# A change to a kernel

A Trainium2 kernel in Tile for eight cores. Each change is traced through the code before it is run; then its result is given, and at the end why.

## The inputs

From the reference program:

~~~python
kernel_name = 'mk_recurrent_d1_jaxref_r4_28ca3b'
~~~

The reference program's inputs, by name, type and shape, before any split over the cores:

~~~text
L0_attn_input_tensor: bfloat16 [2, 4096, 256]
L0_attn_Wx: bfloat16 [512, 256]
L0_attn_Wz: bfloat16 [512, 256]
L0_attn_conv_w: bfloat16 [512, 1, 4]
L0_attn_conv_b: bfloat16 [512]
L0_attn_Wb: bfloat16 [512, 512]
L0_attn_Wc: bfloat16 [512, 512]
L0_attn_Wdt: bfloat16 [8, 512]
L0_attn_b_dt: bfloat16 [8]
L0_attn_log_a: bfloat16 [8]
L0_attn_d_param: bfloat16 [8]
L0_attn_gn_w: bfloat16 [512]
L0_attn_gn_b: bfloat16 [512]
L0_attn_Wout: bfloat16 [256, 512]
L0_ffn_Wr: bfloat16 [256, 8]
L0_ffn_br: bfloat16 [8]
L0_ffn_W_up: bfloat16 [4, 256, 682]
L0_ffn_b_up: bfloat16 [4, 682]
L0_ffn_W_down: bfloat16 [8, 682, 256]
L0_ffn_b_down: bfloat16 [8, 256]
~~~

## The kernel

This version passes the check below.

~~~python
import ml_dtypes
import numpy as np
import concourse.bass as bass
from concourse import mybir
BF = mybir.dt.bfloat16
F32 = mybir.dt.float32
I32 = mybir.dt.int32
ALU = mybir.AluOpType
ACT = mybir.ActivationFunctionType
AX = mybir.AxisListType.X
ET = mybir.EngineType
R = 8
T = 1024
C = 8
D = 256
F = 682
NG = 4
E = 8
CAP = 64
KTOP = 1024
GROUPS = [list(range(8))]
FT = [(i * 128, min(128, F - i * 128)) for i in range(6)]
def input_shard_spec():
    return {}
def _consts():
    k = np.arange(128)
    ident = np.eye(128)
    tri = (k[:, None] <= k[None, :])
    strict = (k[:, None] > k[None, :])
    ones = np.ones((128, 128))
    blk = (k[:, None] // 64 == k[None, :] // 64)
    iota = np.broadcast_to(k[None, :], (128, 128))
    return np.concatenate([ident, tri, strict, ones, blk, iota], axis=1).astype(ml_dtypes.bfloat16)
def _flags():
    out = np.zeros((8, 16), np.float32)
    for r in range(8):
        out[r, 0] = float(r % 4 != 0)
        for q in range(8):
            out[r, 1 + q] = float(q // 4 == r // 4)
        for q in range(3):
            out[r, 9 + q] = float(q < r % 4)
    return out
def kernel(tc, ins, outs):
    nc = tc.nc
    ins = {k: a[:] for k, a in ins.items()}
    out = outs[0][:]
    v, s, g, pe = nc.vector, nc.scalar, nc.gpsimd, nc.tensor
    x = ins["L0_attn_input_tensor"].rearrange("b l d -> (b l) d")
    cst_d = nc.inline_tensor(_consts(), name="kconsts")
    flg_d = nc.inline_tensor(_flags(), name="kflags")
    pid = nc.sync.partition_id()
    pidv = nc.vector.partition_id()
    with (
        tc.sbuf_pool(name="w", bufs=1) as W,
        tc.sbuf_pool(name="t2", bufs=2) as P2,
        tc.psum_pool(name="pb", bufs=2) as PB,
        tc.psum_pool(name="pm", bufs=3) as PM,
        tc.psum_pool(name="pq", bufs=1) as PQ,
        tc.manual_schedule(engines={ET.PE, ET.Activation, ET.DVE}),
    ):
        def big(dt=F32):
            return PB.tile([128, 1024], dt, name="big", tag="big")
        def md(shape, dt=F32):
            return PM.tile(shape, dt, name="md", tag="md")
        def bc(ap, shape):
            return ap.to_broadcast(shape)
        xt = W.tile([128, C, D], BF, name="xt")
        xh = W.tile([3, D], BF, name="xh")
        cst = W.tile([128, 6, 128], BF, name="cst")
        flg = W.tile([128, 16], F32, name="flg")
        s.preload_act_table_set("natural_log_exp_and_others")
        for i in range(4):
            nc.sync.dma_start(out=xt[:, 2 * i:2 * i + 2],
                              in_=x[bass.ds(pid * T + 256 * i, 256), :].rearrange("(c p) d -> p c d", p=128))
        nc.scalar.dma_start(out=cst[:], in_=cst_d[:, :].rearrange("p (a b) -> p a b", a=6))
        ident, tri, strict, ones, blk, iota = (cst[:, i, :] for i in range(6))
        def loadw(name, t, p, q):
            w = W.tile([128, t, p], BF, name=name, tag=name)
            q.dma_start(out=w[:], in_=ins["L0_attn_" + name].rearrange("(t p) d -> p t d", p=128))
            return w
        wr = W.tile([128, 2, 8], BF, name="wr")
        nc.scalar.dma_start(out=wr[:], in_=ins["L0_ffn_Wr"].rearrange("(t p) e -> p t e", p=128))
        def brd(key, n):
            t = W.tile([128, n], BF, name="b_" + key)
            nc.sync.dma_start(out=t[:], in_=ins[key].unsqueeze(0).to_broadcast([128, n]))
            return t
        Wx = loadw("Wx", 4, 256, nc.scalar)
        nc.sync.dma_start(out=xh[:], in_=x[bass.ds(((pid + 7) % 8) * T + (T - 3), 3), :])
        nc.sync.dma_start(out=flg[:], in_=flg_d[bass.ds(pid, 1), :].to_broadcast([128, 16]))
        br_b = brd("L0_ffn_br", 8)
        cw = W.tile([128, 4, 4], BF, name="cw")
        nc.sync.dma_start(out=cw[:], in_=ins["L0_attn_conv_w"].rearrange("(t p) o k -> p t (o k)", p=128))
        vec = W.tile([12, 128], BF, name="vec")
        for i, key in enumerate(("conv_b", "gn_w", "gn_b")):
            nc.sync.dma_start(out=vec[4 * i:4 * i + 4, :], in_=ins["L0_attn_" + key].rearrange("(t p) -> t p", p=128))
        Wb = loadw("Wb", 4, 512, nc.sync)
        Wc = loadw("Wc", 4, 512, nc.sync)
        Wdt = W.tile([8, 512], BF, name="Wdt")
        nc.sync.dma_start(out=Wdt[:], in_=ins["L0_attn_Wdt"])
        bdt_b = brd("L0_attn_b_dt", 8)
        la_b = brd("L0_attn_log_a", 8)
        dp_b = brd("L0_attn_d_param", 8)
        Wz = loadw("Wz", 4, 256, nc.sync)
        Wo = W.tile([128, 2, 512], BF, name="Wo")
        nc.sync.dma_start(out=Wo[:], in_=ins["L0_attn_Wout"].rearrange("(t p) d -> p t d", p=128))
        bup = W.tile([4, F], BF, name="bup")
        nc.sync.dma_start(out=bup[:], in_=ins["L0_ffn_b_up"])
        Wu = W.tile([128, NG, 2, F], BF, name="Wu")
        for gi in range(NG):
            nc.sync.dma_start(out=Wu[:, gi], in_=ins["L0_ffn_W_up"][gi].rearrange("(t p) f -> p t f", p=128))
        Wd = W.tile([128, NG, 6, 2, D], BF, name="Wd", tag="Wd")
        for e in range(E):
            src = ins["L0_ffn_W_down"][e]
            nc.sync.dma_start(out=Wd[:, e // 2, 0:5, e % 2, :], in_=src[0:640].rearrange("(t p) d -> p t d", p=128))
            nc.sync.dma_start(out=Wd[0:42, e // 2, 5, e % 2, :], in_=src[640:682])
        nc.sync.dma_start(out=Wd[42:43, :, 5], in_=ins["L0_ffn_b_down"].rearrange("(g a) d -> g a d", a=2).unsqueeze(0))
        eps = W.tile([128, 1], F32, name="eps")
        v.memset(eps[:], 1e-5)
        def rsqrt(dst, var):
            s.activation(out=dst, in_=var, func=ACT.Ln, bias=eps[0:dst.shape[0], :])
            s.activation(out=dst, in_=dst, func=ACT.Exp, scale=-0.5)
        st = W.tile([128, C, 6], F32, name="st")
        mv = W.tile([128, C, 2], F32, name="mv")
        rstd = W.tile([128, C], F32, name="rstd")
        xn = W.tile([128, C, D], BF, name="xn")
        xT = W.tile([128, 2, T], BF, name="xT", tag="xT")
        xnT = W.tile([128, 2, T + 3], BF, name="xnT")
        pk = [big(BF), big(BF)]
        for c in range(C):
            for k in range(2):
                pe.transpose(pk[k][:, c * 128:(c + 1) * 128], xt[:, c, k * 128:(k + 1) * 128], ident)
            v.bn_stats(out=st[:, c], in_=xt[:, c])
            v.bn_aggr(out=mv[:, c], in_=st[:, c])
        for k in range(2):
            s.copy(out=xT[:, k], in_=pk[k][:])
        rsqrt(rstd[:], mv[:, :, 1])
        sth = W.tile([3, 6], F32, name="sth")
        mvh = W.tile([3, 2], F32, name="mvh")
        rsh = W.tile([3, 1], F32, name="rsh")
        xnh = W.tile([3, D], BF, name="xnh")
        v.bn_stats(out=sth[:], in_=xh[:])
        v.bn_aggr(out=mvh[:], in_=sth[:])
        rsqrt(rsh[:], mvh[:, 1:2])
        pr = md([128, C, 8])
        for c in range(C):
            for k in range(2):
                pe.matmul(pr[:, c], lhsT=xT[:, k, c * 128:(c + 1) * 128], rhs=wr[:, k], start=k == 0, stop=k == 1)
        pcs = md([128, 8])
        for k in range(2):
            pe.matmul(pcs[:], lhsT=ones, rhs=wr[:, k], start=k == 0, stop=k == 1)
        csum = W.tile([128, 8], F32, name="csum")
        v.tensor_copy(out=csum[:], in_=pcs[:])
        lg = W.tile([128, C, 8], F32, name="lg")
        lt = W.tile([128, C, 8], F32, name="lt")
        v.tensor_tensor(out=lt[:], in0=bc(mv[:, :, 0:1], [128, C, 8]), in1=bc(csum[:].unsqueeze(1), [128, C, 8]), op=ALU.mult)
        v.tensor_tensor(out=lg[:], in0=pr[:], in1=lt[:], op=ALU.subtract)
        v.tensor_tensor(out=lg[:], in0=lg[:], in1=bc(rstd[:].unsqueeze(2), [128, C, 8]), op=ALU.mult)
        v.tensor_tensor(out=lg[:], in0=lg[:], in1=bc(br_b[:].unsqueeze(1), [128, C, 8]), op=ALU.add)
        mx = W.tile([128, C], F32, name="mx")
        v.tensor_reduce(out=mx[:], in_=lg[:], axis=AX, op=ALU.max)
        v.tensor_tensor(out=lg[:], in0=lg[:], in1=bc(mx[:].unsqueeze(2), [128, C, 8]), op=ALU.subtract)
        s.activation(out=lg[:], in_=lg[:], func=ACT.Exp)
        sx = W.tile([128, C], F32, name="sx")
        for c in range(C):
            v.tensor_scalar(out=xn[:, c], in0=xt[:, c], scalar1=mv[:, c, 0:1], scalar2=rstd[:, c:c + 1],
                            op0=ALU.subtract, op1=ALU.mult)
        v.tensor_reduce(out=sx[:], in_=lg[:], axis=AX, op=ALU.add)
        v.reciprocal(out=sx[:], in_=sx[:])
        sc = W.tile([128, E, C], F32, name="sc")
        v.tensor_tensor(out=sc[:], in0=lg[:].rearrange("p c e -> p e c"),
                        in1=bc(sx[:].unsqueeze(1), [128, E, C]), op=ALU.mult)
        rs = W.tile([128, R, C], F32, name="rs")
        with tc.collective(replica_groups=GROUPS, shared_outs=[rs[:]], sems=1, stream="a") as cc:
            n = cc.remote_dma_broadcast_einops(rs[:], sc[:], remote_sem=cc.sems[0], rearrange="R p S f -> S p R f")
            cc.wait_inc(cc.sems[0], n, acquire=[rs[:]])
        v.tensor_scalar(out=rsh[:], in0=rsh[:], scalar1=flg[0:3, 0:1], scalar2=None, op0=ALU.mult)
        v.tensor_scalar(out=xnh[:], in0=xh[:], scalar1=mvh[:, 0:1], scalar2=rsh[:], op0=ALU.subtract, op1=ALU.mult)
        def copy(eng, dst, src):
            (s.copy if eng is s else eng.tensor_copy)(out=dst, in_=src)
        def transw(name, w, nt, kt, eng):
            o = W.tile([128, kt, nt * 128], BF, name=name + "T", tag={"Wo": "diag", "Wc": "xT"}.get(name, name + "T"))
            per = 1024 // (nt * 128)
            for k0 in range(0, kt, per):
                p = big(BF)
                for kk in range(per):
                    for t in range(nt):
                        pe.transpose(p[:, (kk * nt + t) * 128:(kk * nt + t + 1) * 128],
                                     w[:, t, (k0 + kk) * 128:(k0 + kk + 1) * 128], ident)
                copy(eng, o[:, k0:k0 + per].rearrange("p a b -> p (a b)"), p[:])
            return o
        WxT = transw("Wx", Wx, 4, 2, s)
        vecT = W.tile([128, 12], F32, name="vecT")
        p = md([128, 12], BF)
        pe.transpose(p[:], vec[:], ident[0:12, 0:12])
        s.copy(out=vecT[:], in_=p[:])
        cwf = W.tile([128, 16], F32, name="cwf")
        s.copy(out=cwf[:], in_=cw[:].rearrange("p t k -> p (t k)"))
        diag = W.tile([128, 16, 128], BF, name="diag")
        for i in range(16):
            g.tensor_scalar(out=diag[:, i], in0=ident, scalar1=cwf[:, i:i + 1], scalar2=None, op0=ALU.mult)
        for k in range(2):
            p = big(BF)
            for c in range(C):
                pe.transpose(p[:, c * 128:(c + 1) * 128], xn[:, c, k * 128:(k + 1) * 128], ident)
            v.tensor_copy(out=xnT[:, k, 3:3 + T], in_=p[:])
        p = md([128, 2, 4], BF)
        for k in range(2):
            pe.transpose(p[:, k, 0:3], xnh[:, k * 128:(k + 1) * 128], ident[0:3, 0:3])
        v.tensor_copy(out=xnT[:, :, 0:3], in_=p[:, :, 0:3])
        onesf = W.tile([128, 128], F32, name="onesf")
        v.memset(onesf[:], 1.0)
        cand = W.tile([128, 1], I32, name="cand")
        v.memset(cand[:], 1 << 29)
        junk = W.tile([128, R * C], BF, name="junk")
        rsf = rs[:].rearrange("p r c -> p (r c)")
        srch = {"b": 30, "cand": cand, "cnt": None}
        def compare():
            cnt = P2.tile([128, 1], F32, name="cnt")
            v.tensor_scalar(out=junk[:], in0=rsf, scalar1=srch["cand"][:].bitcast(F32), scalar2=0.0, op0=ALU.is_ge,
                            op1=ALU.add, accum_out=cnt[:])
            srch["cnt"] = cnt
        def tick():
            if srch["b"] < 0:
                return
            if srch["b"] == 30:
                compare()
                srch["b"] = 29
                return
            b = srch["b"]
            pc = PQ.tile([128, 1], F32, name="pc")
            pe.matmul(pc[:], lhsT=onesf[:], rhs=srch["cnt"][:], start=True, stop=True)
            m = P2.tile([128, 1], I32, name="m")
            v.tensor_scalar(out=m[:], in0=pc[:], scalar1=float(KTOP), scalar2=float(1 << b), op0=ALU.is_lt, op1=ALU.mult)
            nb = (1 << (b - 1)) if b else 0
            c2 = W.tile([128, 1], I32, name="cand%d" % b)
            v.scalar_tensor_tensor(out=c2[:], in0=m[:], scalar=nb, in1=srch["cand"][:], op0=ALU.bitwise_or, op1=ALU.bitwise_xor)
            srch["cand"] = c2
            srch["b"] = b - 1
            if b:
                compare()
        xp = W.tile([128, 4, T + 3], BF, name="xp", tag="xp")
        ph = md([128, 4, 4])
        for t in range(4):
            for k in range(2):
                pe.matmul(ph[:, t, 0:3], lhsT=WxT[:, k, t * 128:(t + 1) * 128], rhs=xnT[:, k, 0:3], start=k == 0, stop=k == 1)
        v.tensor_copy(out=xp[:, :, 0:3], in_=ph[:, :, 0:3])
        for t in range(4):
            p = big()
            for k in range(2):
                for n in range(2):
                    pe.matmul(p[:, n * 512:(n + 1) * 512], lhsT=WxT[:, k, t * 128:(t + 1) * 128],
                              rhs=xnT[:, k, 3 + n * 512:3 + (n + 1) * 512], start=k == 0, stop=k == 1)
            copy(v if t % 2 == 0 else s, xp[:, t, 3:], p[:])
        WbT = transw("Wb", Wb, 4, 4, s)
        xc = W.tile([128, 4, T], BF, name="xc")
        for t in range(4):
            p = big()
            for k in range(4):
                for n in range(2):
                    pe.matmul(p[:, n * 512:(n + 1) * 512], lhsT=diag[:, t * 4 + k],
                              rhs=xp[:, t, n * 512 + k:n * 512 + k + 512], start=k == 0, stop=k == 3)
            s.activation(out=xc[:, t], in_=p[:], func=ACT.Silu, bias=vecT[:, t:t + 1])
            tick()
        WdtT = W.tile([128, 4, 8], BF, name="WdtT")
        p = md([128, 4, 8], BF)
        for k in range(4):
            pe.transpose(p[:, k], Wdt[:, k * 128:(k + 1) * 128], ident[0:8, 0:8])
        v.tensor_copy(out=WdtT[:], in_=p[:])
        WcT = transw("Wc", Wc, 4, 4, v)
        tick()
        pd = md([128, C, 8])
        for c in range(C):
            for k in range(4):
                pe.matmul(pd[:, c], lhsT=xc[:, k, c * 128:(c + 1) * 128], rhs=WdtT[:, k], start=k == 0, stop=k == 3)
        dr = W.tile([128, C, 8], F32, name="dr")
        v.tensor_tensor(out=dr[:], in0=pd[:], in1=bc(bdt_b[:].unsqueeze(1), [128, C, 8]), op=ALU.add)
        da = W.tile([128, C, 8], F32, name="da")
        s.activation(out=da[:], in_=dr[:], func=ACT.Abs)
        s.activation(out=da[:], in_=da[:], func=ACT.Exp, scale=-1.0)
        s.activation(out=da[:], in_=da[:], func=ACT.Ln, bias=1.0)
        ea = W.tile([128, 8], F32, name="ea")
        s.activation(out=ea[:], in_=la_b[:], func=ACT.Exp)
        BT = W.tile([128, 4, T], BF, name="BT", tag="BT")
        CT = W.tile([128, 4, T], BF, name="CT", tag="CT")
        def proj(wt, dst, t, eng):
            p = big()
            for k in range(4):
                for n in range(2):
                    pe.matmul(p[:, n * 512:(n + 1) * 512], lhsT=wt[:, k, t * 128:(t + 1) * 128],
                              rhs=xc[:, k, n * 512:(n + 1) * 512], start=k == 0, stop=k == 3)
            copy(eng, dst[:, t], p[:])
        proj(WbT, BT, 0, s)
        tick()
        dt_ = W.tile([128, C, 8], F32, name="dt_")
        v.scalar_tensor_tensor(out=dt_[:].rearrange("p c h -> p (c h)"), in0=dr[:].rearrange("p c h -> p (c h)"), scalar=0.0,
                               in1=da[:].rearrange("p c h -> p (c h)"), op0=ALU.max, op1=ALU.add)
        adt = W.tile([128, C, 8], BF, name="adt")
        v.scalar_tensor_tensor(out=adt[:], in0=dt_[:], scalar=-1.0, in1=bc(ea[:].unsqueeze(1), [128, C, 8]),
                               op0=ALU.mult, op1=ALU.mult)
        adf = W.tile([128, C, 8], F32, name="adf")
        v.tensor_copy(out=adf[:], in_=adt[:])
        adr = W.tile([128, C, 8, 64], BF, name="adr", tag="adr")
        g.tensor_copy(out=adr[:], in_=bc(adt[:].unsqueeze(3), [128, C, 8, 64]))
        prem = md([128, C, 8])
        pe.matmul(prem[:].rearrange("p c h -> p (c h)"), lhsT=strict, rhs=adt[:].rearrange("p c h -> p (c h)"),
                  start=True, stop=True)
        wd = W.tile([128, C, 8], F32, name="wd")
        s.activation(out=wd[:], in_=prem[:], func=ACT.Exp)
        proj(WbT, BT, 1, v)
        tick()
        proj(WbT, BT, 2, s)
        tick()
        proj(WbT, BT, 3, v)
        tick()
        proj(WcT, CT, 0, s)
        tick()
        ecum = W.tile([128, 4, T], BF, name="ecum", tag="ecum")
        ctot = W.tile([128, 4, C], F32, name="ctot")
        for t in range(4):
            p = big()
            for c in range(C):
                pe.matmul(p[:, c * 128:(c + 1) * 128], lhsT=adr[:, c, 2 * t:2 * t + 2].rearrange("p a b -> p (a b)"), rhs=tri,
                          start=True, stop=True)
            s.activation(out=ecum[:, t], in_=p[:], func=ACT.Exp)
            v.tensor_copy(out=ctot[:, t], in_=p[:].rearrange("p (c i) -> p c i", c=C)[:, :, 127])
            tick()
            if t < 3:
                proj(WcT, CT, t + 1, (v, s, v)[t])
                tick()
        estart = W.tile([128, 4, C + 1], F32, name="estart")
        v.memset(estart[:, :, 0], 0.0)
        for c in range(C):
            v.tensor_tensor(out=estart[:, :, c + 1], in0=estart[:, :, c], in1=ctot[:, :, c], op=ALU.add)
        s.activation(out=estart[:], in_=estart[:], func=ACT.Exp)
        dch = W.tile([128, 4, C], F32, name="dch")
        s.activation(out=dch[:], in_=ctot[:], func=ACT.Exp)
        Cl = ecum
        for t in range(4):
            v.tensor_tensor(out=Cl[:, t], in0=CT[:, t], in1=ecum[:, t], op=ALU.mult)
        tick()
        dsel = W.tile([128, 4], F32, name="dsel")
        dpv = dp_b[:].rearrange("p (t a) -> p a t", a=2)
        v.tensor_copy(out=dsel[0:64], in_=dpv[0:64, 0])
        v.tensor_copy(out=dsel[64:128], in_=dpv[64:128, 1])
        dgd = W.tile([128, 4, 128], BF, name="dgd")
        for t in range(4):
            v.tensor_scalar(out=dgd[:, t], in0=ident, scalar1=dsel[:, t:t + 1], scalar2=None, op0=ALU.mult)
        tick()
        ysb = W.tile([128, 4, T], BF, name="ysb")
        Cg = W.tile([128, 4, T], BF, name="Cg", tag="xp")
        st_ = {"S": None, "Sb": None}
        ctxs = {}
        def ssd_front(c):
            cs = slice(c * 128, (c + 1) * 128)
            Rm = P2.tile([128, 8, 128], BF, name="Rm")
            for h in range(8):
                v.tensor_scalar(out=Rm[:, (h % 2) * 4 + h // 2], in0=tri, scalar1=adf[:, c, h:h + 1], scalar2=None, op0=ALU.mult)
            p = big()
            for n_ in range(2):
                pe.matmul(p[:, n_ * 512:(n_ + 1) * 512], lhsT=strict,
                          rhs=Rm[:, n_ * 4:(n_ + 1) * 4].rearrange("p a b -> p (a b)"), start=True, stop=True)
            Em = P2.tile([128, 8, 128], BF, name="Em")
            s.activation(out=Em[:].rearrange("p a b -> p (a b)"), in_=p[:], func=ACT.Exp)
            g.affine_select(out=Em[:], in_=Em[:], pattern=[[0, 8], [1, 128]], compare_op=ALU.is_ge, fill=0.0,
                            base=0, channel_multiplier=-1)
            p = md([128, 1024], BF)
            for t in range(4):
                pe.transpose(p[:, t * 128:(t + 1) * 128], xc[:, t, cs], ident)
                pe.transpose(p[:, 512 + t * 128:512 + (t + 1) * 128], BT[:, t, cs], ident)
            Xt = P2.tile([128, 8, 64], BF, name="Xt")
            Bt = P2.tile([128, 8, 64], BF, name="Bt")
            v.tensor_tensor(out=Xt[:], in0=p[:, 0:512].rearrange("p (h q) -> p h q", h=8),
                            in1=bc(dt_[:, c].unsqueeze(2), [128, 8, 64]), op=ALU.mult)
            v.tensor_tensor(out=Bt[:], in0=p[:, 512:].rearrange("p (h q) -> p h q", h=8),
                            in1=bc(wd[:, c].unsqueeze(2), [128, 8, 64]), op=ALU.mult)
            ctxs[c] = (Em, Xt, Bt)
        def ssd_back(c):
            cs = slice(c * 128, (c + 1) * 128)
            Em, Xt, Bt = ctxs.pop(c)
            S, Sb = st_["S"], st_["Sb"]
            pt = md([128, 4, 64])
            for h in range(8):
                t, o = h // 2, (h % 2) * 64
                pe.matmul(pt[o:o + 64, t], lhsT=Bt[:, h], rhs=Xt[:, h], start=True, stop=True)
            p = big()
            for h in range(8):
                t, o = h // 2, (h % 2) * 64
                pe.matmul(p[:, o * 8 + t * 128:o * 8 + (t + 1) * 128], lhsT=BT[o:o + 64, t, cs], rhs=CT[o:o + 64, t, cs],
                          start=True, stop=True)
            v.tensor_tensor(out=Em[:].rearrange("p a b -> p (a b)"), in0=p[:], in1=Em[:].rearrange("p a b -> p (a b)"), op=ALU.mult)
            S2 = P2.tile([128, 4, 64], F32, name="S2")
            if c == 0:
                v.tensor_copy(out=S2[:], in_=pt[:])
            else:
                v.tensor_tensor(out=S2[:], in0=S[:], in1=bc(dch[:, :, c:c + 1], [128, 4, 64]), op=ALU.mult)
                v.tensor_tensor(out=S2[:], in0=S2[:], in1=pt[:], op=ALU.add)
            st_["S"] = S2
            py = md([128, 4, 128])
            for t in range(4):
                pe.matmul(py[:, t], lhsT=dgd[:, t], rhs=xc[:, t, cs], start=t == 0, stop=False)
            if c:
                for h in range(8):
                    t, o = h // 2, (h % 2) * 64
                    pe.matmul(py[o:o + 64, t], lhsT=Sb[o:o + 64, t], rhs=Cl[o:o + 64, t, cs], start=False, stop=False)
            for h in range(8):
                t, o = h // 2, (h % 2) * 64
                pe.matmul(py[o:o + 64, t], lhsT=Xt[:, h], rhs=Em[:, (h % 2) * 4 + t], start=False, stop=h >= 6)
            s.copy(out=ysb[:, :, cs], in_=py[:])
            if c < C - 1:
                Sb = P2.tile([128, 4, 64], BF, name="Sb")
                g.tensor_copy(out=Sb[:], in_=S2[:])
                st_["Sb"] = Sb
        ssd_front(0)
        for c in range(C):
            if c + 1 < C:
                ssd_front(c + 1)
            tick()
            ssd_back(c)
            tick()
        while srch["b"] >= 0:
            tick()
        for t in range(4):
            g.tensor_tensor(out=Cg[:, t].rearrange("p (c i) -> p c i", c=C), in0=Cl[:, t].rearrange("p (c i) -> p c i", c=C),
                            in1=bc(estart[:, t, 0:C].unsqueeze(2), [128, C, 128]), op=ALU.mult)
        thr = W.tile([128, R, 1], F32, name="thr")
        thm = W.tile([128, 1], F32, name="thm")
        v.tensor_copy(out=thm[:], in_=srch["cand"][:].bitcast(F32))
        with tc.collective(replica_groups=GROUPS, shared_outs=[thr[:]], sems=1, stream="a") as cc:
            n = cc.remote_dma_broadcast_einops(thr[:], thm[:], remote_sem=cc.sems[0], repeat="R p f -> S p R f")
            cc.wait_inc(cc.sems[0], n, acquire=[thr[:]])
        mine = W.tile([128, 260], F32, name="mine")
        v.tensor_copy(out=mine[:, 0:256].rearrange("p (t n) -> p t n", t=4), in_=st_["S"][:])
        v.tensor_copy(out=mine[:, 256:260], in_=estart[:, :, C])
        every = W.tile([128, R, 260], F32, name="every", tag="CT")
        with tc.collective(replica_groups=GROUPS, shared_outs=[every[:]], sems=1, stream="b") as cc:
            n = cc.remote_dma_broadcast_einops(every[:], mine[:], remote_sem=cc.sems[0], repeat="R p f -> S p R f")
            cc.wait_inc(cc.sems[0], n, acquire=[every[:]])
        WzT = transw("Wz", Wz, 4, 2, s)
        WoT = transw("Wo", Wo, 2, 4, v)
        bupT = W.tile([128, 6, NG], F32, name="bupT")
        p = md([128, 6, NG], BF)
        for m_, (f0, fn) in enumerate(FT):
            pe.transpose(p[0:fn, m_], bup[:, f0:f0 + fn], ident[0:4, 0:4])
        v.tensor_copy(out=bupT[:, 0:5], in_=p[:, 0:5])
        v.tensor_copy(out=bupT[0:42, 5], in_=p[0:42, 5])
        sz = W.tile([128, 4, T], BF, name="sz")
        for t in range(4):
            p = big()
            for k in range(2):
                for n_ in range(2):
                    pe.matmul(p[:, n_ * 512:(n_ + 1) * 512], lhsT=WzT[:, k, t * 128:(t + 1) * 128],
                              rhs=xnT[:, k, 3 + n_ * 512:3 + (n_ + 1) * 512], start=k == 0, stop=k == 1)
            s.activation(out=sz[:, t], in_=p[:], func=ACT.Silu)
        msk = W.tile([128, C, E], F32, name="msk")
        gmb = W.tile([128, C, E], BF, name="gmb")
        gm = W.tile([128, C, E], F32, name="gm")
        mb = W.tile([128, C, E], BF, name="mb")
        scv = sc[:].rearrange("p e c -> p c e")
        v.tensor_tensor(out=msk[:], in0=scv, in1=bc(thr[:].rearrange("p r o -> p o r"), [128, C, E]), op=ALU.is_ge)
        v.tensor_copy(out=mb[:], in_=msk[:])
        v.tensor_tensor(out=gm[:], in0=msk[:], in1=scv, op=ALU.mult)
        v.tensor_copy(out=gmb[:], in_=gm[:])
        pp = md([128, C, E])
        pt = md([128, 4, E])
        mbv = mb[:].rearrange("p (b a) e -> p a b e", a=2)
        ppv = pp[:].rearrange("p (b a) e -> p a b e", a=2)
        pe.matmul(pp[:], lhsT=tri, rhs=mb[:], start=True, stop=False)
        pe.matmul(ppv[:, 1], lhsT=ones, rhs=mbv[:, 0], start=False, stop=True)
        pe.matmul(pt[:], lhsT=ones, rhs=mbv[:, 0], start=True, stop=False)
        pe.matmul(pt[:], lhsT=ones, rhs=mbv[:, 1], start=False, stop=True)
        pos = W.tile([128, C, E], F32, name="pos")
        posb = W.tile([128, C, E], BF, name="posb")
        v.tensor_tensor(out=pos[:], in0=pp[:], in1=msk[:], op=ALU.mult)
        v.tensor_scalar(out=posb[:], in0=pos[:], scalar1=-1.0, scalar2=None, op0=ALU.add)
        PP = W.tile([128, C, E, CAP], BF, name="PP", tag="adr")
        PGs = []
        PT = W.tile([128, 4, NG, 256], BF, name="PT", tag="BT")
        xs = W.tile([128, 2, 4, E * CAP], BF, name="xs", tag="xc")
        for c in range(C):
            v.tensor_tensor(out=PP[:, c], in0=bc(iota[:, 0:CAP].unsqueeze(1), [128, E, CAP]),
                            in1=bc(posb[:, c].unsqueeze(2), [128, E, CAP]), op=ALU.is_equal)
            PG = P2.tile([128, E, CAP], BF, name="PG")
            g.tensor_tensor(out=PG[:], in0=PP[:, c], in1=bc(gmb[:, c].unsqueeze(2), [128, E, CAP]), op=ALU.mult)
            PGs.append(PG)
            b = c // 2
            if c % 2:
                p = big()
                for k in range(2):
                    for a in range(2):
                        pe.matmul(p[:, k * 512:(k + 1) * 512], lhsT=xn[:, 2 * b + a, k * 128:(k + 1) * 128],
                                  rhs=PP[:, 2 * b + a].rearrange("p e k -> p (e k)"), start=a == 0, stop=a == 1)
                s.copy(out=xs[:, :, b], in_=p[:].rearrange("p (k n) -> p k n", k=2))
                p = md([128, NG, 256], BF)
                for gi in range(NG):
                    for a in range(2):
                        pe.transpose(p[:, gi, a * 128:(a + 1) * 128], PGs[2 * b + a][:, 2 * gi:2 * gi + 2].rearrange("p e k -> p (e k)"), ident)
                v.tensor_copy(out=PT[:, b], in_=p[:])
        ovf = W.tile([128, 1], F32, name="ovf")
        ovi = W.tile([128, 1], I32, name="ovi")
        v.tensor_reduce(out=ovf[:], in_=pt[:].rearrange("p b e -> p (b e)"), axis=AX, op=ALU.max)
        v.tensor_copy(out=ovi[:], in_=ovf[:])
        base = (pidv // 4) * 4
        S0f = W.tile([128, 4, 64], F32, name="S0f")
        aq = W.tile([128, 2, 4], F32, name="aq")
        own = W.tile([128, 3, 260], F32, name="own")
        for q in range(3):
            v.tensor_scalar(out=own[:, q], in0=every[:, bass.ds(base + q, 1), :].rearrange("p o f -> p (o f)"), scalar1=flg[:, 9 + q:10 + q],
                            scalar2=None, op0=ALU.mult)
        S0v = S0f[:].rearrange("p t n -> p (t n)")
        for q in range(1, 3):
            v.tensor_scalar(out=aq[:, q - 1], in0=own[:, q, 256:260], scalar1=1.0, scalar2=flg[:, 9 + q:10 + q], op0=ALU.add, op1=ALU.subtract)
        for q in range(1, 3):
            v.tensor_tensor(out=S0f[:], in0=(own[:, 0, 0:256].rearrange("p (t n) -> p t n", t=4) if q == 1 else S0f[:]),
                            in1=bc(aq[:, q - 1].unsqueeze(2), [128, 4, 64]), op=ALU.mult)
            v.tensor_tensor(out=S0v, in0=S0v, in1=own[:, q, 0:256], op=ALU.add)
        S0 = W.tile([128, 4, 64], BF, name="S0")
        v.tensor_copy(out=S0[:], in_=S0f[:])
        yb = ysb
        gst = W.tile([128, 8], F32, name="gst")
        sq = W.tile([128, T], BF, name="sq")
        for t in range(4):
            p = big()
            for n in range(2):
                for o in (0, 64):
                    pe.matmul(p[o:o + 64, n * 512:(n + 1) * 512], lhsT=S0[o:o + 64, t],
                              rhs=Cg[o:o + 64, t, n * 512:(n + 1) * 512], start=True, stop=True)
            v.scalar_tensor_tensor(out=yb[:, t], in0=p[:], scalar=1.0, in1=ysb[:, t], op0=ALU.mult, op1=ALU.add,
                                   accum_out=gst[:, t:t + 1])
            s.activation(out=sq[:], in_=yb[:, t], func=ACT.Square, accum_out=gst[:, 4 + t:5 + t])
        gall = W.tile([128, R, 8], F32, name="gall")
        with tc.collective(replica_groups=GROUPS, shared_outs=[gall[:]], sems=1, stream="b") as cc:
            n = cc.remote_dma_broadcast_einops(gall[:], gst[:], remote_sem=cc.sems[0], repeat="R p f -> S p R f")
            cc.wait_inc(cc.sems[0], n, acquire=[gall[:]])
        v.tensor_tensor(out=gall[:], in0=gall[:], in1=bc(flg[:, 1:9].unsqueeze(2), [128, R, 8]), op=ALU.mult)
        gs = W.tile([128, 8], F32, name="gs")
        v.tensor_reduce(out=gs[:], in_=gall[:].rearrange("p r f -> p f r"), axis=AX, op=ALU.add)
        blkf = W.tile([128, 128], F32, name="blkf")
        g.tensor_copy(out=blkf[:], in_=blk)
        pg = md([128, 8])
        pe.matmul(pg[:], lhsT=blkf[:], rhs=gs[:], start=True, stop=True)
        gmean = W.tile([128, 8], F32, name="gmean")
        v.tensor_scalar(out=gmean[:], in0=pg[:], scalar1=1.0 / (4096 * 64), scalar2=None, op0=ALU.mult)
        gv = W.tile([128, 4], F32, name="gv")
        v.tensor_tensor(out=gv[:], in0=gmean[:, 0:4], in1=gmean[:, 0:4], op=ALU.mult)
        v.tensor_tensor(out=gv[:], in0=gmean[:, 4:8], in1=gv[:], op=ALU.subtract)
        v.tensor_scalar(out=gv[:], in0=gv[:], scalar1=0.0, scalar2=None, op0=ALU.max)
        rsqrt(gv[:], gv[:])
        ga = W.tile([128, 4], F32, name="ga")
        gb = W.tile([128, 4], F32, name="gb")
        v.tensor_tensor(out=ga[:], in0=gv[:], in1=vecT[:, 4:8], op=ALU.mult)
        v.tensor_tensor(out=gb[:], in0=ga[:], in1=gmean[:, 0:4], op=ALU.mult)
        v.tensor_tensor(out=gb[:], in0=vecT[:, 8:12], in1=gb[:], op=ALU.subtract)
        og = yb
        for t in range(4):
            v.tensor_scalar(out=og[:, t], in0=yb[:, t], scalar1=ga[:, t:t + 1], scalar2=gb[:, t:t + 1], op0=ALU.mult, op1=ALU.add)
            v.tensor_tensor(out=og[:, t], in0=og[:, t], in1=sz[:, t], op=ALU.mult)
        mid = W.tile([128, 2, 6, 512], BF, name="mid")
        v.memset(mid[32:43, :, 5], 1.0)
        oe = W.tile([128, 4, NG, D], BF, name="oe", tag="adr")
        for gi in range(NG):
            mg = mid[:, gi % 2]
            for m_, (f0, fn) in enumerate(FT):
                p = md([128, 512])
                for k in range(2):
                    pe.matmul(p[0:fn], lhsT=Wu[:, gi, k, f0:f0 + fn], rhs=xs[:, k, :, gi * 128:(gi + 1) * 128], start=k == 0, stop=k == 1)
                s.activation(out=mg[0:fn, m_], in_=p[0:fn], func=ACT.Silu, bias=bupT[0:fn, m_, gi:gi + 1])
            for b2 in range(2):
                p = md([128, 2, D])
                for b1 in range(2):
                    b = 2 * b2 + b1
                    for m_ in range(6):
                        kn = (128, 128, 128, 128, 128, 43)[m_]
                        for j in range(2):
                            pe.matmul(p[64 * j:64 * j + 64, b1], lhsT=mg[0:kn, m_, b * 128 + j * 64:b * 128 + j * 64 + 64],
                                      rhs=Wd[0:kn, gi, m_, j], start=m_ == 0, stop=m_ == 5)
                v.tensor_copy(out=oe[:, 2 * b2:2 * b2 + 2, gi], in_=p[:])
        gf = W.tile([128, C, D], BF, name="gf", tag="Wb")
        for b in range(4):
            p = md([128, 2, D])
            for a in range(2):
                for gi in range(NG):
                    pe.matmul(p[:, a], lhsT=PT[:, b, gi, a * 128:(a + 1) * 128], rhs=oe[:, b, gi], start=gi == 0, stop=gi == NG - 1)
            s.activation(out=gf[:, 2 * b:2 * b + 2], in_=p[:], func=ACT.Silu)
        acc = W.tile([128, C, D], F32, name="acc", tag="ecum")
        cntr = nc.values_load(ovi[0:1, 0:1], engines=(ET.PE, ET.Activation, ET.DVE), min_val=0, max_val=256)
        with tc.If(cntr > CAP):
            for gi in range(NG):
                for hf in range(2):
                    mg = mid[:, hf]
                    for m_, (f0, fn) in enumerate(FT):
                        p = md([128, 512])
                        for k in range(2):
                            pe.matmul(p[0:fn], lhsT=Wu[:, gi, k, f0:f0 + fn],
                                      rhs=xnT[:, k, 3 + hf * 512:3 + (hf + 1) * 512], start=k == 0, stop=k == 1)
                        s.activation(out=mg[0:fn, m_], in_=p[0:fn], func=ACT.Silu, bias=bupT[0:fn, m_, gi:gi + 1])
                    for c1 in range(4):
                        c = hf * 4 + c1
                        p = md([128, 2, D])
                        for m_ in range(6):
                            kn = (128, 128, 128, 128, 128, 43)[m_]
                            pe.matmul(p[:], lhsT=mg[0:kn, m_, c1 * 128:(c1 + 1) * 128], rhs=Wd[0:kn, gi, m_], start=m_ == 0, stop=m_ == 5)
                        for j in range(2):
                            e = 2 * gi + j
                            if e == 0:
                                v.tensor_scalar(out=acc[:, c], in0=p[:, j], scalar1=gm[:, c, e:e + 1], scalar2=None, op0=ALU.mult)
                            else:
                                v.scalar_tensor_tensor(out=acc[:, c], in0=p[:, j], scalar=gm[:, c, e:e + 1], in1=acc[:, c],
                                                       op0=ALU.mult, op1=ALU.add)
            s.activation(out=gf[:], in_=acc[:], func=ACT.Silu)
        res = W.tile([128, C, D], BF, name="res", tag="Wc")
        for c in range(C):
            p = md([128, D])
            for k in range(4):
                pe.matmul(p[:], lhsT=og[:, k, c * 128:(c + 1) * 128], rhs=WoT[:, k], start=k == 0, stop=k == 3)
            tmp = P2.tile([128, D], F32, name="tmp")
            v.tensor_tensor(out=tmp[:], in0=p[:], in1=gf[:, c], op=ALU.mult)
            v.tensor_tensor(out=res[:, c], in0=tmp[:], in1=xt[:, c], op=ALU.add)
        full = W.tile([128, R, C * D], BF, name="full", tag="Wd")
        with tc.collective(replica_groups=GROUPS, shared_outs=[full[:]], sems=1, stream="b") as cc:
            n = cc.remote_dma_broadcast_einops(full[:], res[:].rearrange("p c d -> p (c d)"), remote_sem=cc.sems[0],
                                               repeat="R p f -> S p R f")
            cc.wait_inc(cc.sems[0], n, acquire=[full[:]])
        ov = out.rearrange("b l d -> (b l) d").rearrange("(r c p) d -> r p c d", r=R, p=128)
        for r in range(R):
            nc.sync.dma_start(out=ov[r], in_=full[:, r].rearrange("p (c d) -> p c d", c=C))
~~~

## The check

Each version is built for the chip and then run in the instruction-level simulator with its race detector on. The run must end, and the outputs must be finite and agree with the reference within bounds. A version can fail by a data race, a semaphore race, a deadlock, NaN or inf, wrong values, a read of memory that it has not written, or a refusal by the build. The simulator fills memory that was never written with NaN and refuses most reads of bytes that still belong to an earlier tile. Tile gives a tile its slot at its first write; tiles of one tag take their slots in the order in which the code first writes them, while other ready work may be reordered; a deadlock over slots is found when the kernel is built. The race detector takes semaphore waits and drains, with what follows from them, as order. Queue order serves between TensorE's matmuls and transposes, except in the row-tile case below; on another engine it does not order a compute instruction's write after an earlier compute instruction's read, whatever the distance. It also counts as data races, when nothing orders them, two engines on one PSUM bank and 32-partition quadrant, reads included; two matmuls from different row tiles of one tiling mode into one bank and quadrant; and two Pool instructions in which different Q7 cores both read or both write the same 16 partitions, the cores being counted from each operand's start partition. A wait on an engine's compute instruction covers its earlier compute instructions. Most reads of SBUF or PSUM bytes last written under another tensor's name are refused, padding included.

## Change 1, to the kernel above

~~~diff
--- before.py
+++ after.py
@@ -30,7 +30,8 @@
     ones = np.ones((128, 128))
     blk = (k[:, None] // 64 == k[None, :] // 64)
     iota = np.broadcast_to(k[None, :], (128, 128))
-    return np.concatenate([ident, tri, strict, ones, blk, iota], axis=1).astype(ml_dtypes.bfloat16)
+    neg = np.where(k[:, None] > k[None, :], -1e30, 0.0)
+    return np.concatenate([ident, tri, strict, ones, blk, iota, neg], axis=1).astype(ml_dtypes.bfloat16)
 def _flags():
     out = np.zeros((8, 16), np.float32)
     for r in range(8):
@@ -66,14 +67,14 @@
             return ap.to_broadcast(shape)
         xt = W.tile([128, C, D], BF, name="xt")
         xh = W.tile([3, D], BF, name="xh")
-        cst = W.tile([128, 6, 128], BF, name="cst")
+        cst = W.tile([128, 7, 128], BF, name="cst")
         flg = W.tile([128, 16], F32, name="flg")
         s.preload_act_table_set("natural_log_exp_and_others")
         for i in range(4):
             nc.sync.dma_start(out=xt[:, 2 * i:2 * i + 2],
                               in_=x[bass.ds(pid * T + 256 * i, 256), :].rearrange("(c p) d -> p c d", p=128))
-        nc.scalar.dma_start(out=cst[:], in_=cst_d[:, :].rearrange("p (a b) -> p a b", a=6))
-        ident, tri, strict, ones, blk, iota = (cst[:, i, :] for i in range(6))
+        nc.scalar.dma_start(out=cst[:], in_=cst_d[:, :].rearrange("p (a b) -> p a b", a=7))
+        ident, tri, strict, ones, blk, iota, neg = (cst[:, i, :] for i in range(7))
         def loadw(name, t, p, q):
             w = W.tile([128, t, p], BF, name=name, tag=name)
             q.dma_start(out=w[:], in_=ins["L0_attn_" + name].rearrange("(t p) d -> p t d", p=128))
@@ -268,6 +269,7 @@
         v.tensor_copy(out=WdtT[:], in_=p[:])
         WcT = transw("Wc", Wc, 4, 4, v)
         tick()
+        s.preload_act_table_set("natural_log_exp_and_others")
         pd = md([128, C, 8])
         for c in range(C):
             for k in range(4):
@@ -297,15 +299,17 @@
         adt = W.tile([128, C, 8], BF, name="adt")
         v.scalar_tensor_tensor(out=adt[:], in0=dt_[:], scalar=-1.0, in1=bc(ea[:].unsqueeze(1), [128, C, 8]),
                                op0=ALU.mult, op1=ALU.mult)
-        adf = W.tile([128, C, 8], F32, name="adf")
-        v.tensor_copy(out=adf[:], in_=adt[:])
-        adr = W.tile([128, C, 8, 64], BF, name="adr", tag="adr")
-        g.tensor_copy(out=adr[:], in_=bc(adt[:].unsqueeze(3), [128, C, 8, 64]))
-        prem = md([128, C, 8])
-        pe.matmul(prem[:].rearrange("p c h -> p (c h)"), lhsT=strict, rhs=adt[:].rearrange("p c h -> p (c h)"),
-                  start=True, stop=True)
+        prem = md([128, 2, C * 8])
+        for i, m_ in enumerate((strict, tri)):
+            pe.matmul(prem[:, i], lhsT=m_, rhs=adt[:].rearrange("p c h -> p (c h)"), start=True, stop=True)
         wd = W.tile([128, C, 8], F32, name="wd")
-        s.activation(out=wd[:], in_=prem[:], func=ACT.Exp)
+        wdb = W.tile([128, C, 8], BF, name="wdb")
+        ebias = W.tile([128, C, 8], F32, name="ebias")
+        v.tensor_scalar(out=ebias[:], in0=dt_[:], scalar1=1e-37, scalar2=None, op0=ALU.max)
+        s.activation(out=ebias[:], in_=ebias[:], func=ACT.Ln)
+        s.activation(out=wd[:].rearrange("p c h -> p (c h)"), in_=prem[:, 0], func=ACT.Exp)
+        v.tensor_tensor(out=ebias[:].rearrange("p c h -> p (c h)"), in0=ebias[:].rearrange("p c h -> p (c h)"), in1=prem[:, 1], op=ALU.subtract)
+        v.tensor_tensor(out=wdb[:], in0=wd[:], in1=dt_[:], op=ALU.mult)
         proj(WbT, BT, 1, v)
         tick()
         proj(WbT, BT, 2, s)
@@ -319,8 +323,9 @@
         for t in range(4):
             p = big()
             for c in range(C):
-                pe.matmul(p[:, c * 128:(c + 1) * 128], lhsT=adr[:, c, 2 * t:2 * t + 2].rearrange("p a b -> p (a b)"), rhs=tri,
-                          start=True, stop=True)
+                for o in (0, 64):
+                    pe.matmul(p[o:o + 64, c * 128:(c + 1) * 128], lhsT=bc(adt[:, c, 2 * t + o // 64:2 * t + o // 64 + 1], [128, 64]),
+                              rhs=tri, start=True, stop=True)
             s.activation(out=ecum[:, t], in_=p[:], func=ACT.Exp)
             v.tensor_copy(out=ctot[:, t], in_=p[:].rearrange("p (c i) -> p c i", c=C)[:, :, 127])
             tick()
@@ -350,29 +355,37 @@
         Cg = W.tile([128, 4, T], BF, name="Cg", tag="xp")
         st_ = {"S": None, "Sb": None}
         ctxs = {}
+        def ssd_st(c):
+            cs = slice(c * 128, (c + 1) * 128)
+            p = big()
+            for h in range(8):
+                t, o = h // 2, (h % 2) * 64
+                pe.matmul(p[:, o * 8 + t * 128:o * 8 + (t + 1) * 128], lhsT=BT[o:o + 64, t, cs], rhs=CT[o:o + 64, t, cs],
+                          start=True, stop=True)
+            Em = ctxs[c][0]
+            v.tensor_tensor(out=Em[:].rearrange("p a b -> p (a b)"), in0=p[:], in1=Em[:].rearrange("p a b -> p (a b)"), op=ALU.mult)
         def ssd_front(c):
             cs = slice(c * 128, (c + 1) * 128)
-            Rm = P2.tile([128, 8, 128], BF, name="Rm")
-            for h in range(8):
-                v.tensor_scalar(out=Rm[:, (h % 2) * 4 + h // 2], in0=tri, scalar1=adf[:, c, h:h + 1], scalar2=None, op0=ALU.mult)
-            p = big()
-            for n_ in range(2):
-                pe.matmul(p[:, n_ * 512:(n_ + 1) * 512], lhsT=strict,
-                          rhs=Rm[:, n_ * 4:(n_ + 1) * 4].rearrange("p a b -> p (a b)"), start=True, stop=True)
+            p = big()
             Em = P2.tile([128, 8, 128], BF, name="Em")
-            s.activation(out=Em[:].rearrange("p a b -> p (a b)"), in_=p[:], func=ACT.Exp)
-            g.affine_select(out=Em[:], in_=Em[:], pattern=[[0, 8], [1, 128]], compare_op=ALU.is_ge, fill=0.0,
-                            base=0, channel_multiplier=-1)
+            for o in range(2):
+                pe.matmul(p[:, o * 512:(o + 1) * 512], lhsT=ident, rhs=bc(neg.unsqueeze(1), [128, 4, 128]), start=True, stop=False)
+                for t in range(4):
+                    pe.matmul(p[:, (o * 4 + t) * 128:(o * 4 + t + 1) * 128], lhsT=bc(adt[:, c, 2 * t + o:2 * t + o + 1], [128, 128]), rhs=tri,
+                              start=False, stop=t == 3)
+            for o in range(2):
+                for t in range(4):
+                    sl = o * 4 + t
+                    s.activation(out=Em[:, sl], in_=p[:, sl * 128:(sl + 1) * 128], func=ACT.Exp, bias=ebias[:, c, 2 * t + o:2 * t + o + 1])
             p = md([128, 1024], BF)
             for t in range(4):
                 pe.transpose(p[:, t * 128:(t + 1) * 128], xc[:, t, cs], ident)
                 pe.transpose(p[:, 512 + t * 128:512 + (t + 1) * 128], BT[:, t, cs], ident)
             Xt = P2.tile([128, 8, 64], BF, name="Xt")
             Bt = P2.tile([128, 8, 64], BF, name="Bt")
-            v.tensor_tensor(out=Xt[:], in0=p[:, 0:512].rearrange("p (h q) -> p h q", h=8),
-                            in1=bc(dt_[:, c].unsqueeze(2), [128, 8, 64]), op=ALU.mult)
+            s.copy(out=Xt[:].rearrange("p h q -> p (h q)"), in_=p[:, 0:512])
             v.tensor_tensor(out=Bt[:], in0=p[:, 512:].rearrange("p (h q) -> p h q", h=8),
-                            in1=bc(wd[:, c].unsqueeze(2), [128, 8, 64]), op=ALU.mult)
+                            in1=bc(wdb[:, c].unsqueeze(2), [128, 8, 64]), op=ALU.mult)
             ctxs[c] = (Em, Xt, Bt)
         def ssd_back(c):
             cs = slice(c * 128, (c + 1) * 128)
@@ -382,12 +395,6 @@
             for h in range(8):
                 t, o = h // 2, (h % 2) * 64
                 pe.matmul(pt[o:o + 64, t], lhsT=Bt[:, h], rhs=Xt[:, h], start=True, stop=True)
-            p = big()
-            for h in range(8):
-                t, o = h // 2, (h % 2) * 64
-                pe.matmul(p[:, o * 8 + t * 128:o * 8 + (t + 1) * 128], lhsT=BT[o:o + 64, t, cs], rhs=CT[o:o + 64, t, cs],
-                          start=True, stop=True)
-            v.tensor_tensor(out=Em[:].rearrange("p a b -> p (a b)"), in0=p[:], in1=Em[:].rearrange("p a b -> p (a b)"), op=ALU.mult)
             S2 = P2.tile([128, 4, 64], F32, name="S2")
             if c == 0:
                 v.tensor_copy(out=S2[:], in_=pt[:])
@@ -410,8 +417,10 @@
                 Sb = P2.tile([128, 4, 64], BF, name="Sb")
                 g.tensor_copy(out=Sb[:], in_=S2[:])
                 st_["Sb"] = Sb
+            g.tensor_tensor(out=Cg[:, :, cs], in0=Cl[:, :, cs], in1=bc(estart[:, :, c:c + 1], [128, 4, 128]), op=ALU.mult)
         ssd_front(0)
         for c in range(C):
+            ssd_st(c)
             if c + 1 < C:
                 ssd_front(c + 1)
             tick()
@@ -419,22 +428,18 @@
             tick()
         while srch["b"] >= 0:
             tick()
-        for t in range(4):
-            g.tensor_tensor(out=Cg[:, t].rearrange("p (c i) -> p c i", c=C), in0=Cl[:, t].rearrange("p (c i) -> p c i", c=C),
-                            in1=bc(estart[:, t, 0:C].unsqueeze(2), [128, C, 128]), op=ALU.mult)
         thr = W.tile([128, R, 1], F32, name="thr")
         thm = W.tile([128, 1], F32, name="thm")
-        v.tensor_copy(out=thm[:], in_=srch["cand"][:].bitcast(F32))
-        with tc.collective(replica_groups=GROUPS, shared_outs=[thr[:]], sems=1, stream="a") as cc:
-            n = cc.remote_dma_broadcast_einops(thr[:], thm[:], remote_sem=cc.sems[0], repeat="R p f -> S p R f")
-            cc.wait_inc(cc.sems[0], n, acquire=[thr[:]])
         mine = W.tile([128, 260], F32, name="mine")
         v.tensor_copy(out=mine[:, 0:256].rearrange("p (t n) -> p t n", t=4), in_=st_["S"][:])
         v.tensor_copy(out=mine[:, 256:260], in_=estart[:, :, C])
+        v.tensor_copy(out=thm[:], in_=srch["cand"][:].bitcast(F32))
         every = W.tile([128, R, 260], F32, name="every", tag="CT")
-        with tc.collective(replica_groups=GROUPS, shared_outs=[every[:]], sems=1, stream="b") as cc:
-            n = cc.remote_dma_broadcast_einops(every[:], mine[:], remote_sem=cc.sems[0], repeat="R p f -> S p R f")
-            cc.wait_inc(cc.sems[0], n, acquire=[every[:]])
+        with tc.collective(replica_groups=GROUPS, shared_outs=[every[:], thr[:]], sems=2, stream="a") as cc:
+            n1 = cc.remote_dma_broadcast_einops(thr[:], thm[:], remote_sem=cc.sems[1], repeat="R p f -> S p R f")
+            n0 = cc.remote_dma_broadcast_einops(every[:], mine[:], remote_sem=cc.sems[0], repeat="R p f -> S p R f")
+            cc.wait_inc(cc.sems[1], n1, acquire=[thr[:]])
+            cc.wait_inc(cc.sems[0], n0, acquire=[every[:]])
         WzT = transw("Wz", Wz, 4, 2, s)
         WoT = transw("Wo", Wo, 2, 4, v)
         bupT = W.tile([128, 6, NG], F32, name="bupT")
~~~

### Trace

1. The hunks, in order.
 - `_consts` gains `neg` (-1e30 where k > m); `cst` becomes [128, 7, 128], and the load and unpacking use 7.
 - A second `preload_act_table_set` follows `transw("Wc", ...)`.
 - `adf` and `adr` go. `prem` becomes [128, 2, 64] (tag md, one bank). `wdb` and `ebias` are new.
 - The `ecum` matmuls take a broadcast of `adt` as stationary, in two 64-column halves.
 - `ssd_st` is new. `ssd_front` drops `Rm` and `affine_select`, builds the exponent in PSUM and applies Exp eight times with a bias. `Xt` becomes a plain copy, and `Bt` uses `wdb`.
 - `ssd_back` loses its B·C product and gains one Pool write of `Cg`; the later `Cg` loop goes.
 - The `thr` and `every` collectives merge: stream "a", two semaphores.

2. Constants. Seven blocks of 128 columns give 896, and `a=7` matches. -1e30 is finite in bf16. `neg` lies in `cst`, filled by the same DMA as `ident`. SBUF: `cst` grows by 256 bytes per partition, while `Rm` in two slots gives back 4096. The `adr` tag survives through `PP` (8·8·64·2 = 8192 bytes) and `oe`. Space closes.

3. Does any line still read a deleted name? `adf` fed only `Rm`, and `adr` only the `ecum` stationary; both readers are rewritten. `strict` still feeds `prem`. Closed.

4. `prem`. Two matmuls with `start=True` write columns 0-63 and 64-127 of one bank. The second clears the bits of the first, but the Trainium skill's PSUM page says that clearing leaves the data; each group has only one matmul. `strict` gives the sum over k > m, as before; `tri` as stationary gives the sum over k <= m, the inclusive cumulative sum at row m. ScalarE reads part 0 and VectorE part 1 of the same bank. This is one tile, and Tile orders two engines on one bank of one tensor. `ebias - prem[:, 1]` has one PSUM input.

5. `ebias`. `max(dt_, 1e-37)` keeps Ln finite. VectorE writes, ScalarE applies Ln in place, VectorE subtracts: three dependent steps on one tile. The final content is ln(dt_m) - cum_m. `wdb` = `wd`·`dt_` is written before the first front. In manual order, PE waits for `adt`, ScalarE runs Ln then Exp, and VectorE then subtracts; no instruction waits on a later one.

6. `ecum`. For t = 0, c = 0 the two matmuls take `adt[:, 0, 0:1]` to partitions 0-63 and `adt[:, 0, 1:2]` to 64-127. The old `adr` slice held the same columns, head 2t repeated 64 times, then head 2t+1. At t = 3 the heads are 6 and 7. Is the shared bank a collision or a lost flag? K is 128 in both, so they are column tiles, not different row tiles, and the zero region covers only the written quadrants. Closed. A step-0 stationary remains as an operand question: its elements are bf16 at 2-byte offsets, and the TensorE page's fast-load step range, -1023 to 1024, contains 0.

7. `ssd_front`, exponent. For o = 0 the first matmul has `ident` and `neg` repeated four times: 512 columns, bank 0, `start=True`. A [128, 4, 128] moving operand into [128, 512] has the same element count. Then t = 0..3 add into columns 0-127 up to 384-511 with `start=False`; the bits there are set, so they accumulate. Each gives out[m, n] = sum over k <= n of adt[k], that is cum_n. o = 1 fills bank 1 the same way. Every column is written and the last matmul of each half has stop.

8. Is the masked exponential right? For m <= n the input is cum_n and the bias makes it ln(dt_m) + cum_n - cum_m, which is ln(dt_m) plus the old sum over m < k <= n. For m > n it is about -1e30, and Exp yields 0; no overflow occurs before masking. Slot `sl = o*4+t` takes head 2t+o, matching `(h % 2) * 4 + h // 2`. Cancellation of cumulative sums in fp32 costs roughly 1e-4 even for sums near 1000.

9. Is dt applied exactly once? Output path: `Em` holds dt, `Xt` is raw. State path: `Bt` holds wd·dt, `Xt` is raw. Once each. `wdb` in bf16 adds one rounding of up to 0.4%, the same order as the bf16 rounding of `Bt`.

10. The PSUM tile `p` of `ssd_front`: ScalarE copies columns 0-511 and VectorE reads 512-1023, both in one bank of one tile. As in step 4, Tile serializes these. Both are reads of transposes already written.

11. `ssd_st` layout. o = 64 gives 512 + t·128, so row tile 0 writes bank 0 and row tile 64 writes bank 1; no two row tiles share a bank. The product has the (o, t) order of `Em`.

12. Slots over the loop. c = 0: `ssd_front(0)` takes the first `Em`; `ssd_st(0)` takes the other big slot and multiplies `Em(0)`; `ssd_front(1)` takes a second `Em`; `ssd_back(0)` reads `Em(0)`. c = 3: `ssd_front(4)` needs the slot of `Em(2)`, last read by `ssd_back(2)`, earlier on PE. c = 7: no front; `ssd_st(7)` and `ssd_back(7)` finish. `Xt` and `Bt` follow the same pattern. Each big tile is evacuated before its second successor, and `pt` and `py` stay within three md slots. No cycle appears.

13. `Cg` on Pool. For chunk c it writes `Cg[:, :, cs]` from `Cl` and `estart[:, :, c:c+1]`, the old formula. Its tag "xp" was last read by the convolution matmuls, long finished. `Cl` and `estart` are complete before the loop, and `acc` reuses "ecum" only later. c = 0..7 covers all 1024 columns. All operands start at partition 0, so each core keeps its own 16 partitions beside `Sb`'s copy. Closed.

14. Merged collective. `every` occupies CT's slot, whose last readers are now in `ssd_st(7)`, earlier than before. Could a peer write into CT too soon? `every` stays in `shared_outs`, the declaration that covered it before, and every core runs the same order. `thm` and `mine` are written above the sends. `sems[1]` counts only `thr`, `sems[0]` only `every`, and each wait uses its own count with the matching acquire. `gall` and `full` remain on stream "b"; `gall`'s input depends on `every` through `own`, `S0` and `gst`. The internals of the collective helper are not printed.

15. Second table preload: it names the set already used, stands after the last Silu of the convolution, and is followed by Abs, Exp and Ln. The ScalarE page lists exp and ln in that set, and abs among the functions that every set holds. Values are unaffected.

16. Weighing. No certain fault stands. The riskiest new access is the remote write of `every` into CT's old bytes in the merged collective; `shared_outs=[every[:], thr[:]]` with separate semaphores closes it as far as the lines show. Next is the accumulation over `neg`, closed by `start=True` over the full 512 columns. The remaining doubt is the builder's treatment of step-0 stationaries and of two waits in one collective. The forecast is a pass.

Verdict before the run: it passes the check (chance of passing: 80 in 100).

### Result

The version passed the check.

## Why change 1 passed

A near version produced NaN or inf:

~~~text
concourse.bass_interp.WorkerFailure: Worker process crashed during simulation: 1 (exit code 1), 2 (exit code 1), 3 (exit code 1), 4 (exit code 1), 5 (exit code 1), 6 (exit code 1), 7 (exit code 1), 8 (exit code 1)
Worker 1 raised bass_rust.NonfiniteError: dt.float32@big_865_set+128:[[1024, 128], [1, 128]]_acted has 1626 nonfinite elements, 9.92431640625%
(The other workers' errors are in this exception's `raised`, and on stderr.)
~~~

From that version to this one:

~~~diff
--- before.py
+++ after.py
@@ -31,5 +31,6 @@
     blk = (k[:, None] // 64 == k[None, :] // 64)
     iota = np.broadcast_to(k[None, :], (128, 128))
-    return np.concatenate([ident, tri, strict, ones, blk, iota], axis=1).astype(ml_dtypes.bfloat16)
+    neg = np.where(k[:, None] > k[None, :], -1e30, 0.0)
+    return np.concatenate([ident, tri, strict, ones, blk, iota, neg], axis=1).astype(ml_dtypes.bfloat16)
 def _flags():
     out = np.zeros((8, 16), np.float32)
@@ -67,5 +68,5 @@
         xt = W.tile([128, C, D], BF, name="xt")
         xh = W.tile([3, D], BF, name="xh")
-        cst = W.tile([128, 6, 128], BF, name="cst")
+        cst = W.tile([128, 7, 128], BF, name="cst")
         flg = W.tile([128, 16], F32, name="flg")
         s.preload_act_table_set("natural_log_exp_and_others")
@@ -73,6 +74,6 @@
             nc.sync.dma_start(out=xt[:, 2 * i:2 * i + 2],
                               in_=x[bass.ds(pid * T + 256 * i, 256), :].rearrange("(c p) d -> p c d", p=128))
-        nc.scalar.dma_start(out=cst[:], in_=cst_d[:, :].rearrange("p (a b) -> p a b", a=6))
-        ident, tri, strict, ones, blk, iota = (cst[:, i, :] for i in range(6))
+        nc.scalar.dma_start(out=cst[:], in_=cst_d[:, :].rearrange("p (a b) -> p a b", a=7))
+        ident, tri, strict, ones, blk, iota, neg = (cst[:, i, :] for i in range(7))
         def loadw(name, t, p, q):
             w = W.tile([128, t, p], BF, name=name, tag=name)
@@ -368,12 +369,13 @@
             p = big()
             Em = P2.tile([128, 8, 128], BF, name="Em")
-            for h in range(8):
-                sl = (h % 2) * 4 + h // 2
-                pe.matmul(p[:, sl * 128:(sl + 1) * 128], lhsT=bc(adt[:, c, h:h + 1], [128, 128]), rhs=tri, start=True, stop=True)
-            for h in range(8):
-                sl = (h % 2) * 4 + h // 2
-                s.activation(out=Em[:, sl], in_=p[:, sl * 128:(sl + 1) * 128], func=ACT.Exp, bias=ebias[:, c, h:h + 1])
-            g.affine_select(out=Em[:], in_=Em[:], pattern=[[0, 8], [1, 128]], compare_op=ALU.is_ge, fill=0.0,
-                            base=0, channel_multiplier=-1)
+            for o in range(2):
+                pe.matmul(p[:, o * 512:(o + 1) * 512], lhsT=ident, rhs=bc(neg.unsqueeze(1), [128, 4, 128]), start=True, stop=False)
+                for t in range(4):
+                    pe.matmul(p[:, (o * 4 + t) * 128:(o * 4 + t + 1) * 128], lhsT=bc(adt[:, c, 2 * t + o:2 * t + o + 1], [128, 128]), rhs=tri,
+                              start=False, stop=t == 3)
+            for o in range(2):
+                for t in range(4):
+                    sl = o * 4 + t
+                    s.activation(out=Em[:, sl], in_=p[:, sl * 128:(sl + 1) * 128], func=ACT.Exp, bias=ebias[:, c, 2 * t + o:2 * t + o + 1])
             p = md([128, 1024], BF)
             for t in range(4):
~~~

The fault to avoid is in the exponent for m > n. `ebias` holds ln(dt_m) - cum_m, and the four `tri` matmuls add cum_n. In the lower triangle the input to Exp is then ln(dt_m) plus a positive sum of magnitudes over n < k <= m, because `adt` is negative, and Exp can overflow.

The line that keeps it right is `pe.matmul(..., lhsT=ident, rhs=bc(neg.unsqueeze(1), [128, 4, 128]), start=True, stop=False)`. It writes -1e30 where m > n and 0 elsewhere, in each of the four 128-column blocks of the 512 columns. The next four matmuls use `start=False`, so by the PSUM page they add where the bits are set. Exp then sees about -1e30 and gives 0; for m <= n adding 0 changes nothing.

The near version summed with `start=True`, applied Exp at once, and masked only afterwards with `affine_select`. Its message names `big_865` at offset 128, 128 columns, `_acted`: this is slot 1 (head 2), since the Exp in `ssd_front` is the only activation that reads 128 columns of a `big` tile. 1626 of 16384 elements is 9.924%, within the 8128 places with m > n; the message does not list positions. The rule, that a nonfinite activation result is reported even if a later select would overwrite it, comes from the message and the check.

On a chip. No chip run of this version is shown, and a pass in the simulator leaves that open.

The trace in hindsight. The forecast was right. Step 8 decided it: "no overflow occurs before masking". Step 7 supports it with bits set over 512 columns and `start=False` after.
Step 16 is false in "riskiest new access is the remote write of `every`": the starting kernel already broadcasts `every` into tag "CT"; only the stream and the joint collective, with `thr` moved to `sems[1]`, are new. The mask before Exp was ranked second there.
Step 14 rested on the unprinted collective internals. The pass settles, for the build and the simulator only, the doubts over step-0 stationaries and two waits in one collective.

To carry over. When a decay matrix is rebuilt from separate cumulative sums, check that the masked half is made strongly negative before Exp, since a select after Exp comes too late for a checker that tests each activation result.
